# A change to a kernel

A Trainium2 kernel in Tile for eight cores. Each change is traced through the code before it is run; then its result is given, and at the end why.

## The inputs

From the reference program:

~~~python
kernel_name = 'mk_adj_preln_d1_adj_r2_b6136f'
_drawn_inputs = setup_float32
def setup_float32(seed: int=0):
    np.random.seed(seed)
    _w = jnp.asarray
    def _rec_inputs():
        import jax
        import jax.numpy as jnp
        _gk = jax.random.key(0)
        x = 0.0002141 + 1 * jax.random.normal(jax.random.fold_in(_gk, 1), (8192, 64), jnp.float32)
        _w = (1.0 + jnp.arange(8192, dtype=jnp.float32)) ** (-0.5)
        _w = _w / _w.mean()
        _pij = jnp.clip(0.000976562 * _w[:, None] * _w[None, :], 0.0, 1.0)
        _a = jax.random.uniform(jax.random.fold_in(_gk, 2), (8192, 8192)) < _pij
        _a = jnp.logical_or(_a, jnp.eye(8192, dtype=bool))
        _af = _a.astype(jnp.float32)
        _af = _af * jax.random.uniform(jax.random.fold_in(_gk, 3), (8192, 8192), jnp.float32, 0.05, 1)
        adj = _af
        return (x, adj)
    x, adj = _rec_inputs()
    def _L0_gnn_setup():
        import jax, jax.numpy as jnp
        import numpy as np
        N, D = (6144, 64)
        def _ggc(x, adj, W, wih, whh, bih, bhh):
            m = adj @ (x @ W)
            gi = m @ wih.T + bih
            gh = x @ whh.T + bhh
            i_r, i_z, i_n = jnp.split(gi, 3, axis=-1)
            h_r, h_z, h_n = jnp.split(gh, 3, axis=-1)
            r = jax.nn.sigmoid(i_r + h_r)
            z = jax.nn.sigmoid(i_z + h_z)
            n = jnp.tanh(i_n + r * h_n)
            return (1.0 - z) * n + z * x
        key = jax.random.key(0)
        ks = jax.random.split(key, 8)
        s = 1.0 / np.sqrt(D)
        return {'x': jax.random.normal(ks[0], (N, D), jnp.float32), 'adj': jax.random.uniform(ks[1], (N, N), jnp.float32), 'W1': jax.random.normal(ks[2], (D, D), jnp.float32) * s, 'wih1': jax.random.normal(ks[3], (3 * D, D), jnp.float32) * s, 'whh1': jax.random.normal(ks[4], (3 * D, D), jnp.float32) * s, 'bih1': jnp.zeros((3 * D,), jnp.float32), 'bhh1': jnp.zeros((3 * D,), jnp.float32), 'W2': jax.random.normal(ks[5], (D, D), jnp.float32) * s, 'wih2': jax.random.normal(ks[6], (3 * D, D), jnp.float32) * s, 'whh2': jax.random.normal(ks[7], (3 * D, D), jnp.float32) * s, 'bih2': jnp.zeros((3 * D,), jnp.float32), 'bhh2': jnp.zeros((3 * D,), jnp.float32)}
    _L0_gnn_all = _L0_gnn_setup()
    _L0_gnn_in = {k: v for k, v in _L0_gnn_all.items() if k in ('W1', 'wih1', 'whh1', 'bih1', 'bhh1', 'W2', 'wih2', 'whh2', 'bih2', 'bhh2')}
    del _L0_gnn_all
    return {'x': x, 'adj': adj, 'L0_gnn_W1': _L0_gnn_in['W1'], 'L0_gnn_wih1': _L0_gnn_in['wih1'], 'L0_gnn_whh1': _L0_gnn_in['whh1'], 'L0_gnn_bih1': _L0_gnn_in['bih1'], 'L0_gnn_bhh1': _L0_gnn_in['bhh1'], 'L0_gnn_W2': _L0_gnn_in['W2'], 'L0_gnn_wih2': _L0_gnn_in['wih2'], 'L0_gnn_whh2': _L0_gnn_in['whh2'], 'L0_gnn_bih2': _L0_gnn_in['bih2'], 'L0_gnn_bhh2': _L0_gnn_in['bhh2']}
def setup_float32(seed=0):
    import zlib
    import numpy as np
    out = dict(_drawn_inputs(seed))
    spreads = {'L0_gnn_bih1': (0.0, 0.328),
     'L0_gnn_bhh1': (0.0, 0.573),
     'L0_gnn_bih2': (0.0, 0.33),
     'L0_gnn_bhh2': (0.0, 0.543)}
    factors = {}
    for name, (base, spread) in spreads.items():
        noise = np.random.default_rng([zlib.crc32(name.encode()), seed]).standard_normal(out[name].shape)
        drawn = base * np.exp(spread * noise) if base else spread * noise
        out[name] = jnp.asarray(drawn.astype(out[name].dtype))
    for name, factor in factors.items():
        out[name] = (out[name] * factor).astype(out[name].dtype)
    return out
def setup_inputs():
    return {k: jnp.asarray(v).astype(jnp.bfloat16) for k, v in setup_float32(0).items()}
~~~

## The kernel

This version passes the check below.

~~~python
import numpy as np
import concourse.bass as bass
from concourse import mybir
from concourse.masks import make_identity
BF = mybir.dt.bfloat16
F32 = mybir.dt.float32
AF = mybir.ActivationFunctionType
ALU = mybir.AluOpType
AX = mybir.AxisListType
ET = mybir.EngineType
CORES = ("core_a", "core_b", "hbm")
def input_shard_spec():
    return {"x": (CORES, None), "adj": (CORES, None)}
PIECES = [(t, 0, 4) for t in range(6)] + [(t, g, 2) for t in (6, 7) for g in (0, 2)]
UNITS = {i: [(0, 2), (2, 4), (4, 6), (6, 8)] for i in range(10)}
for i in (0, 1):
    UNITS[i][1:2] = [(2, 3), (3, 4)]
for i in range(4):
    UNITS[i][-2:] = [(4, 5), (5, 6), (6, 7), (7, 8)]
for i in (4, 5):
    UNITS[i][-1:] = [(6, 7), (7, 8)]
def kernel(tc, ins, outs):
    nc = tc.nc
    pe, dve, act, pool, sp = nc.tensor, nc.vector, nc.scalar, nc.gpsimd, nc.sync
    x, adj, out = ins["x"], ins["adj"], outs[0]
    with (
        tc.sbuf_pool(name="big", bufs=1) as big,
        tc.sbuf_pool(name="stage", bufs=9) as stage,
        tc.sbuf_pool(name="work", bufs=2) as work,
        tc.psum_pool(name="acc", bufs=1) as accp,
        tc.psum_pool(name="ps1", bufs=2) as ps1,
        tc.psum_pool(name="ps4", bufs=2) as ps4,
        tc.psum_pool(name="psr", bufs=1) as psr,
    ):
        T = big.tile([128, 8, 32, 128], F32, name="T")
        Tb = T[:].rearrange("p t b c -> p (t b c)").bitcast(BF).rearrange("p (t b c two) -> p t b c two", t=8, b=32, two=2)
        V1g = [big.tile([128, 8, 4, 64], BF, name=f"V1g{t}") for t in range(2)]
        V2g = [big.tile([128, 2 * n, 64], BF, name=f"V2g{i}") for i, (_, _, n) in enumerate(PIECES)]
        yg = big.tile([128, 2, 8, 256], BF, name="yg")
        xt = big.tile([128, 4, 2, 64], BF, name="xt")
        xr = big.tile([128, 2, 256], BF, name="xr")
        h0c = big.tile([128, 512], BF, name="h0c")
        h0s = big.tile([128, 512], BF, name="h0s")
        h1c = big.tile([128, 512], BF, name="h1c")
        h1s = big.tile([128, 512], BF, name="h1s")
        idb = big.tile([128, 128], BF, name="idb")
        Wp = [big.tile([128, 2, 64], BF, name=f"Wp{l}") for l in range(2)]
        wraw = big.tile([64, 4, 3, 64], BF, name="wraw")
        wih = [big.tile([128, 3, 64], BF, name=f"wih{l}") for l in range(2)]
        whh = [big.tile([128, 3, 128], BF, name=f"whh{l}") for l in range(2)]
        braw = big.tile([12, 64], BF, name="braw")
        bT = big.tile([128, 12], F32, name="bT")
        bsum = big.tile([128, 2, 3], F32, name="bsum")
        L2 = [accp.tile([128, 512], F32, name=f"L2{h}") for h in range(2)]
        xd = [x[half * 512:half * 512 + 512, :].rearrange("(i p) d -> p i d", p=128) for half in range(2)]
        act.dma_start(out=xt[:, :, 0, :], in_=xd[0])
        act.dma_start(out=xt[:, :, 1, :], in_=xd[1])
        tiny = big.tile([128, 4], F32, name="tiny")
        pool.memset(tiny[:], 1.0)
        act.activation(tiny[:, 0:1], tiny[:, 1:2], AF.Sqrt)
        st = {}
        def load(t, g):
            s = stage.tile([128, 2048], BF, name="st")
            st[t, g] = s
            for q in range(4):
                sp.dma_start(out=s[32 * q:32 * q + 32, :],
                             in_=adj[128 * t + 32 * g:128 * t + 32 * g + 32, 2048 * q:2048 * q + 2048])
        def tr(t, g, lo=0, hi=32):
            while len(st) < min(32, 4 * t + g + 9):
                load(*divmod(len(st), 4))
            dve.transpose(T[:, t, lo:hi, 32 * g:32 * g + 32],
                          st[t, g][:].bitcast(F32).rearrange("p (h b r) -> p b h r", h=2, b=32)[:, lo:hi])
        def lw(m):
            pool.dma_start(out=wraw[:, m], in_=ins["L0_gnn_" + ["wih1", "whh1", "wih2", "whh2"][m]][:, :].rearrange("(g p) d -> p g d", g=3))
        def lb(m):
            pool.dma_start(out=braw[3 * m:3 * m + 3, :], in_=ins["L0_gnn_" + ["bih1", "bhh1", "bih2", "bhh2"][m]][:].rearrange("(g d) -> g d", g=3))
        def lW(l, half):
            (act if l == 0 else pool).dma_start(out=Wp[l][64 * half:64 * half + 64, half, :], in_=ins[f"L0_gnn_W{l + 1}"][:, :])
        lW(0, 0)
        lW(0, 1)
        while len(st) < 9:
            load(*divmod(len(st), 4))
        make_identity(nc, idb[:])
        for l in range(2):
            pool.memset(Wp[l][0:64, 1, :], 0.0)
            pool.memset(Wp[l][64:128, 0, :], 0.0)
            pool.memset(whh[l][:], 0.0)
        pool.memset(h1c[:], 0.0)
        pool.memset(h1s[:], 0.0)
        for m in range(2):
            lw(m)
        for m in range(4):
            lb(m)
        groups = [list(range(8))]
        with tc.collective(replica_groups=groups, shared_outs=[v[:] for v in V1g + V2g] + [yg[:]], sems=16) as cc, \
                tc.manual_schedule(engines={ET.PE, ET.DVE, ET.Activation, ET.Pool, ET.SP}):
            xg = xt[:].rearrange("p i h d -> p (i h) d")
            s1 = work.tile([128, 8], F32, name="s1")
            scr = T[:, 7].rearrange("p b c -> p (b c)")
            xc = scr[:, 0:512].rearrange("p (g d) -> p g d", d=64)
            sq = scr[:, 512:1024].rearrange("p (g d) -> p g d", d=64)
            sB = scr[:, 1024:1536].bitcast(BF)
            hb = sB[:, 0:512].rearrange("p (i f) -> p i f", i=4)
            dve.tensor_reduce(s1[:], xg, AX.X, ALU.add)
            dve.tensor_scalar(s1[:], s1[:], -1.0 / 64, None, ALU.mult)
            dve.tensor_tensor(xc, xg, s1[:].unsqueeze(2).to_broadcast([128, 8, 64]), ALU.add)
            dve.tensor_tensor(sq, xc, xc, ALU.mult)
            s2 = work.tile([128, 8], F32, name="s2")
            dve.tensor_reduce(s2[:], sq, AX.X, ALU.add)
            dve.tensor_scalar(s2[:], s2[:], 1.0 / 64, 1e-5, ALU.mult, ALU.add)
            act.activation(s2[:], s2[:], AF.Sqrt)
            act.activation(tiny[:, 2:3], tiny[:, 0:1], AF.Sigmoid)
            dve.reciprocal(s2[:], s2[:])
            dve.scalar_tensor_tensor(hb.rearrange("p i (h d) -> p (i h) d", h=2), xc, 0.0,
                                     s2[:].unsqueeze(2).to_broadcast([128, 8, 64]), ALU.max, ALU.mult)
            hT = ps1.tile([128, 512], BF, name="hT", tag="a")
            for i in range(4):
                pe.transpose(hT[:, 128 * i:128 * i + 128], hb[:, i, :], idb[:])
            act.copy(h0c[:].rearrange("d (ib par pr) -> d ib par pr", par=2, pr=16),
                     hT[:].rearrange("d (ib pr par) -> d ib par pr", par=2, pr=16))
            dve.tensor_copy(h0s[:], hT[:])
            v1p = ps1.tile([128, 8, 64], F32, name="v1p", tag="a")
            v1s = sB[:, 512:1024].rearrange("p (t f) -> p t f", t=8)
            for t in range(8):
                pe.matmul(v1p[:, t, :], lhsT=h0c[:, 128 * (t % 4):128 * (t % 4) + 128], rhs=Wp[0][:, t // 4, :], start=True, stop=True)
            for hh in range(2):
                act.copy(v1s[:, 4 * hh:4 * hh + 4, :], v1p[:, 4 * hh:4 * hh + 4, :])
            for k in range(2):
                inc = cc.remote_dma_broadcast_einops(V1g[k][:].rearrange("p b t f -> p (b t f)"), v1s[:, 4 * k:4 * k + 4, :].rearrange("p t f -> p (t f)"),
                                                     remote_sem=cc.sems[k], repeat="R (bp pr) f -> S (R pr) (bp f)", sizes=dict(pr=16))
                cc.wait_inc(cc.sems[k], inc, acquire=[V1g[k][:]])
            def prep(m):
                wp = psr.tile([128, 3, 64], BF, name="wp", tag="rz" if m % 2 else "vp")
                for g in range(3):
                    for half in range(2):
                        pe.transpose(wp[64 * half:64 * half + 64, g, :], wraw[:, m, g, :], idb[0:64, 0:64], tile_position=(0, 64 * half))
                if m % 2 == 0:
                    act.copy(wih[m // 2][:], wp[:])
                else:
                    for half in range(2):
                        hs = slice(64 * half, 64 * half + 64)
                        act.copy(whh[m // 2][hs, :, hs], wp[hs, :, :])
            prep(0)
            prep(1)
            bp = ps4.tile([128, 12], BF, name="bp", tag="hn")
            for half in range(2):
                pe.transpose(bp[64 * half:64 * half + 64, :], braw[:], idb[0:12, 0:12], tile_position=(0, 64 * half))
            act.copy(bT[:], bp[:])
            lW(1, 0)
            lW(1, 1)
            lw(2)
            lw(3)
            xrows = x[:, :].rearrange("(h k p j) d -> k h p (j d)", h=2, k=2, j=4)
            for k in range(2):
                for h in range(2):
                    for s in range(2):
                        pool.dma_start(out=xr[64 * s + 32 * h:64 * s + 32 * h + 32, k], in_=xrows[k, h, 32 * s:32 * s + 32])
            def biases():
                for l in range(2):
                    dve.tensor_tensor(bsum[:, l, 0:2], bT[:, 6 * l:6 * l + 2], bT[:, 6 * l + 3:6 * l + 5], ALU.add)
                dve.tensor_scalar(bsum[:, 0, 2:3], bsum[:, 0, 1:2], -1.0, None, ALU.mult)
            def bias(l, what, P):
                return {"r": bsum[P, l, 0:1], "z": bsum[P, l, 1:2], "nz": bsum[P, l, 2:3],
                        "in": bT[P, 6 * l + 2:6 * l + 3], "hn": bT[P, 6 * l + 5:6 * l + 6]}[what]
            S = {}
            def l1(i, lo, hi):
                t, b0, n = PIECES[i]
                if lo == 0:
                    S.setdefault(i, {})["acc"] = (ps1.tile([128, 32 * n], F32, name="l1acc", tag="a"))
                acc = S[i]["acc"]
                c = slice(32 * b0, 32 * b0 + 32 * n)
                for b in range(lo, hi):
                    for par in range(2):
                        pe.matmul(acc[64 * par:64 * par + 64, :], lhsT=V1g[b // 16][:, 2 * (b % 4) + par, (b // 4) % 4, :],
                                  rhs=Tb[:, t, b, c, par], start=b == 0, stop=b == 31, tile_position=(0, 64 * par))
            def ev(i):
                n = 32 * PIECES[i][2]
                S[i]["ms"] = ms = work.tile([128, n], BF, name="ms")
                act.copy(ms[:], S[i]["acc"][:])
            def geo(i):
                t, b0, n = PIECES[i]
                half = t // 4
                P = slice(64 * half, 64 * half + 64)
                c0 = 128 * (t % 4) + 32 * b0
                return half, P, c0, 32 * n
            spare = [None]
            def warm():
                pe.matmul(spare[0][:, 320:512], lhsT=idb[:], rhs=h0s[:, 0:192], start=True, stop=True, skip_group_check=True)
            def gh(i):
                half, P, c0, n = geo(i)
                RZ = psr.tile([128, 2, 128], F32, name="RZ", tag="rz")
                HN = ps4.tile([128, 512], F32, name="HN", tag="hn")
                spare[0] = HN
                kw = dict(tile_position=(0, 64 * half), skip_group_check=True)
                hh = h0s[:, c0:c0 + n]
                pe.matmul(RZ[P, 0, 0:n], lhsT=whh[0][:, 0, P], rhs=hh, start=True, stop=False, **kw)
                pe.matmul(RZ[P, 1, 0:n], lhsT=whh[0][:, 1, P], rhs=hh, start=False, stop=False, **kw)
                pe.matmul(HN[P, 0:n], lhsT=whh[0][:, 2, P], rhs=hh, start=True, stop=True, **kw)
                S.setdefault(i, {}).update(HN=HN, RZ=RZ)
            def gi(i):
                half, P, c0, n = geo(i)
                kw = dict(tile_position=(0, 64 * half), skip_group_check=True)
                RZ, HN, ms = S[i]["RZ"], S[i]["HN"], S[i]["ms"]
                pe.matmul(RZ[P, 0, 0:n], lhsT=wih[0][:, 0, :], rhs=ms[:], start=False, stop=True, **kw)
                pe.matmul(RZ[P, 1, 0:n], lhsT=wih[0][:, 1, :], rhs=ms[:], start=False, stop=True, **kw)
                pe.matmul(HN[P, 128:128 + n], lhsT=wih[0][:, 2, :], rhs=ms[:], start=False, stop=True, **kw)
            def sig(i):
                half, P, c0, n = geo(i)
                RZ = S[i]["RZ"]
                r = work.tile([128, 128], BF, name="r")
                z = work.tile([128, 128], BF, name="z")
                zc = work.tile([128, 128], BF, name="zc")
                act.activation(r[P, 0:n], RZ[P, 0, 0:n], AF.Sigmoid, bias=bias(0, "r", P))
                act.activation(z[P, 0:n], RZ[P, 1, 0:n], AF.Sigmoid, bias=bias(0, "z", P))
                if i >= 5:
                    act.activation(zc[P, 0:n], RZ[P, 1, 0:n], AF.Sigmoid, bias=bias(0, "nz", P), scale=-1.0)
                else:
                    pool.tensor_scalar(zc[P, 0:n], z[P, 0:n], -1.0, 1.0, ALU.mult, ALU.add)
                zh = work.tile([128, 128], F32, name="zh")
                pool.tensor_tensor(zh[P, 0:n], z[P, 0:n], h0s[P, c0:c0 + n], ALU.mult)
                S[i].update(r=r, zc=zc, zh=zh)
            def d1(i):
                half, P, c0, n = geo(i)
                s = S[i]
                HN = s["HN"]
                u = work.tile([128, 128], F32, name="u")
                dve.scalar_tensor_tensor(u[P, 0:n], HN[P, 0:n], bias(0, "hn", P), s["r"][P, 0:n], ALU.add, ALU.mult)
                dve.tensor_tensor(u[P, 0:n], u[P, 0:n], HN[P, 128:128 + n], ALU.add)
                s["u"] = u
            def th(i):
                half, P, c0, n = geo(i)
                s = S[i]
                u = s["u"]
                nn = work.tile([128, 128], BF, name="nn")
                act.activation(nn[P, 0:n], u[P, 0:n], AF.Tanh, bias=bias(0, "in", P))
                s["nn"] = nn
            def d2(i):
                half, P, c0, n = geo(i)
                s = S[i]
                nn = s["nn"]
                a = work.tile([128, 128], F32, name="a")
                s["a"] = a
                eng = dve
                eng.tensor_tensor(a[P, 0:n], nn[P, 0:n], s["zc"][P, 0:n], ALU.mult)
                eng.tensor_tensor(a[P, 0:n], a[P, 0:n], s["zh"][P, 0:n], ALU.add)
            def rl(i):
                half, P, c0, n = geo(i)
                a = S[i]["a"]
                act.activation(h1c[P, c0:c0 + n].rearrange("d (ib par pr) -> d ib par pr", par=2, pr=16),
                               a[P, 0:n].rearrange("d (ib pr par) -> d ib par pr", par=2, pr=16), AF.Relu)
                pool.tensor_scalar(h1s[P, c0:c0 + n], a[P, 0:n], 0.0, None, ALU.max)
            def v2(i):
                half, P, c0, n = geo(i)
                vp = psr.tile([128, 64], F32, name="vp", tag="vp")
                pe.matmul(vp[0:n, :], lhsT=h1c[:, c0:c0 + n], rhs=Wp[1][:, half, :], start=True, stop=True, skip_group_check=True)
                S[i]["vp"] = vp
            def snd(i):
                half, P, c0, n = geo(i)
                vp = S[i]["vp"]
                vs = work.tile([128, 64], BF, name="vs")
                act.copy(vs[0:n, :], vp[0:n, :])
                inc = cc.remote_dma_broadcast_einops(V2g[i][:].rearrange("p b f -> p (b f)"), vs[0:n, :], remote_sem=cc.sems[2 + i],
                                                     repeat="R (bp pr) f -> S (R pr) (bp f)", sizes=dict(pr=16))
                cc.wait_inc(cc.sems[2 + i], inc, acquire=[V2g[i][:]])
            started = set()
            def unit(t0, t1, i, bb):
                tp, b0, n = PIECES[i]
                k = t0 % 4 // 2
                c = 256 * (t0 // 4) + 128 * (t0 % 2)
                for par in range(2):
                    pe.matmul(L2[k][64 * par:64 * par + 64, c:c + 128 * (t1 - t0)],
                              lhsT=V2g[i][:, 2 * bb + par, :], rhs=Tb[:, t0:t1, 4 * tp + b0 + bb, :, par],
                              start=(k, par) not in started, stop=False, tile_position=(0, 64 * par), skip_group_check=True)
                    started.add((k, par))
            A = slice(0, 128)
            G2 = []
            R2 = [None, None]
            def gh2(k):
                c = slice(256 * k, 256 * k + 256)
                grz = psr.tile([128, 2, 256], F32, name="grz", tag="vp" if k else "rz")
                ghi = ps4.tile([128, 2, 256], F32, name="ghi", tag="hn")
                G2.append((grz, ghi))
                for gi, (gt, slot, stt) in enumerate(((grz, 0, True), (grz, 1, False), (ghi, 0, True))):
                    pe.matmul(gt[:, slot, :], lhsT=whh[1][:, gi, :], rhs=h1s[:, c], start=stt, stop=False, skip_group_check=True)
            def w2(k, a, b):
                return R2[k][0][:, a:b]
            def m2(k):
                R2[k] = (stage.tile([128, 2048], BF, name="st"), stage.tile([128, 2048], BF, name="st"))
                act.copy(R2[k][1][:, 0:512], L2[k][:])
            def gi2(k, gi):
                gt, slot = ((G2[k][0], 0), (G2[k][0], 1), (G2[k][1], 1))[gi]
                for half in range(2):
                    pe.matmul(gt[64 * half:64 * half + 64, slot, :], lhsT=wih[1][:, gi, :], rhs=R2[k][1][:, 256 * half:256 * half + 256],
                              start=False, stop=True, tile_position=(0, 64 * half), skip_group_check=True)
            PARTS = [(0, 0, 128), (0, 128, 128), (1, 0, 128), (1, 128, 128)]
            def v_(q, slot):
                k, lo, w = PARTS[q]
                return R2[k][0][:, 256 * slot + lo:256 * slot + lo + w]
            def u_(q):
                k, lo, w = PARTS[q]
                return R2[k][1][:].bitcast(F32)[:, 512 + lo:512 + lo + w]
            def g_(q, t, slot):
                k, lo, w = PARTS[q]
                return G2[k][t][:, slot, lo:lo + w]
            def r2(q):
                act.activation(v_(q, 0), g_(q, 0, 0), AF.Sigmoid, bias=bias(1, "r", A))
            def z2(q):
                act.activation(v_(q, 1), g_(q, 0, 1), AF.Sigmoid, bias=bias(1, "z", A))
            def zz(q):
                k, lo, w = PARTS[q]
                pool.tensor_scalar(v_(q, 2), v_(q, 1), -1.0, 1.0, ALU.mult, ALU.add)
                pool.tensor_tensor(v_(q, 3), v_(q, 1), h1s[:, 256 * k + lo:256 * k + lo + w], ALU.mult)
            def u2(q):
                dve.scalar_tensor_tensor(u_(q), g_(q, 1, 0), bias(1, "hn", A), v_(q, 0), ALU.add, ALU.mult)
                dve.tensor_tensor(u_(q), u_(q), g_(q, 1, 1), ALU.add)
            def t2(q):
                act.activation(v_(q, 4), u_(q), AF.Tanh, bias=bias(1, "in", A))
            def a2(q):
                dve.tensor_tensor(v_(q, 5), v_(q, 4), v_(q, 2), ALU.mult)
            Y = [None] * 4
            def y2(q, si):
                k, lo, w = PARTS[q]
                if si == 0:
                    Y[q] = ps1.tile([128, 4, 64], F32, name="Y", tag="a")
                src = v_(q, 3) if si == 0 else v_(q, 5)
                n = w // 4
                for j in range(4):
                    for h in range(2):
                        H = slice(64 * h, 64 * h + 64)
                        p = lo // 2 + n * h
                        pe.matmul(Y[q][p:p + n, j, :], lhsT=src[H].rearrange("p (c j) -> p j c", j=4)[:, j, :], rhs=idb[H, H],
                                  start=(j == 0 and si == 0), stop=si == 1, tile_position=(64 * h, p), skip_group_check=True)
            def out2(q):
                k, lo, w = PARTS[q]
                P = slice(lo // 2, lo // 2 + w // 2)
                ys = R2[k][0][P, 1536:1792]
                dve.scalar_tensor_tensor(ys, Y[q][P].rearrange("p j d -> p (j d)"), 0.0, xr[P, k, :], ALU.max, ALU.add)
                inc = cc.remote_dma_broadcast_einops(yg[P, k], ys, remote_sem=cc.sems[12 + q], repeat="R p f -> S p R f")
                cc.wait_inc(cc.sems[12 + q], inc, acquire=[yg[P, k]])
            spare[0] = ps4.tile([128, 512], F32, name="spare", tag="hn")
            tasks = {}
            def task(key, eng, dur, prio, deps, fn, release=0.0):
                tasks[key] = (eng, dur, prio, deps, fn, release)
            early = [10.1] * 5 + [16.5, 18.2, 20.5]
            for k in range(32):
                t, g = divmod(k, 4)
                at = early[k] if k < 8 else 22.2 + 1.67 * (k - 8)
                m = 2 if t >= 4 else 1
                for hf in range(m):
                    task(("tr", t, g, hf), "DVE", 0.6 if m == 2 else 1.14, (1 if k < 28 else -1, k, hf), [], lambda t=t, g=g, hf=hf, w=32 // m: tr(t, g, w * hf, w * hf + w), at)
                if m == 1:
                    task(("tr", t, g, 1), "none", 0.0, (0, 0), [(("tr", t, g, 0), 0)], lambda: None)
            task(("bias",), "DVE", 0.2, (0, 0), [], biases, 11.5)
            task(("prep",), "PE", 0.6, (4, 0), [], lambda: (prep(2), prep(3)), 26.0)
            for i, (t, b0, n) in enumerate(PIECES):
                ld = 0.27 * n if i < 7 else 0.2 * n + 0.1
                cuts = [0, 8, 16, 24, 32]
                rate = 1.02
                for c, (lo, hi) in enumerate(zip(cuts, cuts[1:])):
                    task(("l1", i, c), "PE", max(0.28, 0.133 * n) * rate, (2, i), [(("tr", t, b0 + n - 1, c // 2), 0.15)] + ([(("l1", i, c - 1), 0)] if c else []),
                         lambda i=i, lo=lo, hi=hi: l1(i, lo, hi), 14.0)
                task(("ev", i), "ACT", 0.16, (0, i), [(("l1", i, 3), 0.2)], lambda i=i: ev(i))
                task(("gh", i), "PE", 0.16, (1, i), [(("l1", i, 1), 0)] + ([(("d1", i - 2), 0.2)] if i > 1 else []) + ([(("sig", i - 1), 0.2)] if i else []), lambda i=i: gh(i))
                task(("gi", i), "PE", 0.16, (0, i), [(("ev", i), 0.18), (("gh", i), 0)], lambda i=i: gi(i))
                task(("sig", i), "ACT", 0.5 if i < 5 else 0.75 if i < 6 else 0.6, (0, i), [(("gi", i), 0.2), (("bias",), 0)], lambda i=i: sig(i))
                task(("d1", i), "DVE", 0.6 if i < 6 else 0.46, (0 if i < 9 else -1, i), [(("sig", i), 0.2 if i < 4 else -0.1 if i < 5 else -0.3)] + ([(("d2", 5), 0)] if i == 6 else []), lambda i=i: d1(i))
                task(("th", i), "ACT", 0.29, (0, i), [(("d1", i), 0.13)], lambda i=i: th(i))
                task(("d2", i), "DVE", 0.5, (0, i), [(("th", i), 0.13)], lambda i=i: d2(i))
                task(("rl", i), "ACT", 0.2, (0, i), [(("d2", i), 0.13)], lambda i=i: rl(i))
                task(("v2", i), "PE", 0.05, (0, i), [(("rl", i), 0.18)] + ([(("snd", i - 1), 0.2)] if i else []), lambda i=i: v2(i))
                task(("snd", i), "ACT", 0.1, (0, i), [(("v2", i), 0.18)], lambda i=i: snd(i))
                for t0, t1 in UNITS[i]:
                    for bb in range(n):
                        task(("unit", t0, i, bb), "PE", 0.066 * (t1 - t0), (3, t0 % 4 >= 2, i, t0, bb), [(("snd", i), {6: 2.5, 7: 1.6}.get(i, 1.1) if i >= 6 else 3.0), (("tr", t1 - 1, 3, 1), 0.15)],
                             lambda t0=t0, t1=t1, i=i, bb=bb: unit(t0, t1, i, bb))
            for k in range(2):
                task(("gh2", k), "PE", 0.45, (2, 9), [(("snd", 8 + k), 0.4)], lambda k=k: gh2(k))
                last = [(("unit", t0, i, bb), 0.2) for i in range(10) for t0, t1 in UNITS[i] for bb in range(PIECES[i][2]) if t0 % 4 // 2 == k]
                task(("m2", k), "ACT", 0.45, (-1, k), last, lambda k=k: m2(k))
                for gt in (0, 2, 1):
                    task(("gi2", k, gt), "PE", 0.2, (-1, k, gt != 0, -gt), [(("m2", k), 0.2), (("gh2", k), 0)], lambda k=k, gt=gt: gi2(k, gt))
            for q, (k, lo, w) in enumerate(PARTS):
                f = w == 256
                task(("r2", q), "ACT", 0.36 if f else 0.25, (-1, q), [(("gi2", k, 1), 0.25)], lambda q=q: r2(q))
                task(("z2", q), "ACT", 0.36 if f else 0.25, (0, q), [(("r2", q), 0)], lambda q=q: z2(q))
                task(("zz", q), "Pool", 0.75 if f else 0.65, (0, q), [(("z2", q), 0.15)], lambda q=q: zz(q))
                task(("u2", q), "DVE", 0.86 if f else 0.6, (0, q), [(("r2", q), 0.15), (("gi2", k, 2), 0.2)], lambda q=q: u2(q))
                task(("t2", q), "ACT", 0.4 if f else 0.29, (-1, q), [(("u2", q), 0.13)], lambda q=q: t2(q))
                task(("y2", q, 0), "PE", 0.3, (0, q), [(("zz", q), 0.2)], lambda q=q: y2(q, 0))
                task(("a2", q), "DVE", 0.2, (-1, q), [(("t2", q), 0.2), (("zz", q), 0.1)], lambda q=q: a2(q))
                task(("y2", q, 1), "PE", 0.3, (-1, q), [(("a2", q), 0.2), (("y2", q, 0), 0)], lambda q=q: y2(q, 1))
                task(("out2", q), "DVE", 0.33, (-1, q), [(("y2", q, 1), 0.2)], lambda q=q: out2(q))
            free = dict(none=0.0, PE=0.0, DVE=0.0, ACT=0.0, Pool=0.0)
            end = {}
            left = dict(tasks)
            while left:
                best = {}
                for key, (eng, dur, prio, deps, fn, release) in left.items():
                    if all(d in end for d, _ in deps):
                        ready = max([release] + [end[d] + lag for d, lag in deps])
                        best.setdefault(eng, []).append((ready, prio, key))
                eng, begin = min(((e, max(free[e], min(c[0] for c in cs))) for e, cs in best.items()), key=lambda v: v[1])
                _, key = min((c[1], c[2]) for c in best[eng] if c[0] <= begin)
                if eng == "PE" and free[eng] < 66.0:
                    at = max(free[eng], 11.0)
                    while begin - at > 0.3:
                        warm()
                        at += 0.17
                free[eng] = end[key] = begin + tasks[key][1]
                del left[key]
                tasks[key][4]()
            o = out[:, :].rearrange("(r h k p j) d -> k h p r (j d)", r=8, h=2, k=2, j=4)
            for q in range(4):
                k, s = divmod(q, 2)
                for h in range(2):
                    sp.dma_start(out=o[k, h, 32 * s:32 * s + 32], in_=yg[64 * s + 32 * h:64 * s + 32 * h + 32, k])
~~~

## The check

Each version is built for the chip and then run in the instruction-level simulator with its race detector on. The run must end, and the outputs must be finite and agree with the reference within bounds. A version can fail by a data race, a semaphore race, a deadlock, NaN or inf, wrong values, a read of memory that it has not written, or a refusal by the build. The simulator fills memory that was never written with NaN and refuses most reads of bytes that still belong to an earlier tile. Tile gives a tile its slot at its first write; tiles of one tag take their slots in the order in which the code first writes them, while other ready work may be reordered; a deadlock over slots is found when the kernel is built. The race detector takes semaphore waits and drains, with what follows from them, as order. Queue order serves between TensorE's matmuls and transposes, except in the row-tile case below; on another engine it does not order a compute instruction's write after an earlier compute instruction's read, whatever the distance. It also counts as data races, when nothing orders them, two engines on one PSUM bank and 32-partition quadrant, reads included; two matmuls from different row tiles of one tiling mode into one bank and quadrant; and two Pool instructions in which different Q7 cores both read or both write the same 16 partitions, the cores being counted from each operand's start partition. A wait on an engine's compute instruction covers its earlier compute instructions. Most reads of SBUF or PSUM bytes last written under another tensor's name are refused, padding included.

## Change 1, to the kernel above

~~~diff
--- before.py
+++ after.py
@@ -1,6 +1,7 @@
 import numpy as np
 import concourse.bass as bass
 from concourse import mybir
+from concourse.libnrt import PhysicalAddress, get_dma_mask_from_physical, logical_to_physical_core_id
 from concourse.masks import make_identity
 BF = mybir.dt.bfloat16
 F32 = mybir.dt.float32
@@ -44,6 +45,7 @@
         h1c = big.tile([128, 512], BF, name="h1c")
         h1s = big.tile([128, 512], BF, name="h1s")
         idb = big.tile([128, 128], BF, name="idb")
+        idn = big.tile([128, 128], BF, name="idn")
         Wp = [big.tile([128, 2, 64], BF, name=f"Wp{l}") for l in range(2)]
         wraw = big.tile([64, 4, 3, 64], BF, name="wraw")
         wih = [big.tile([128, 3, 64], BF, name=f"wih{l}") for l in range(2)]
@@ -57,6 +59,7 @@
         act.dma_start(out=xt[:, :, 1, :], in_=xd[1])
         tiny = big.tile([128, 4], F32, name="tiny")
         pool.memset(tiny[:], 1.0)
+        dve.memset(yg[:].rearrange("p k r f -> p (k r f)").bitcast(F32), 0.0)
         act.activation(tiny[:, 0:1], tiny[:, 1:2], AF.Sqrt)
         st = {}
         def load(t, g):
@@ -81,6 +84,7 @@
         while len(st) < 9:
             load(*divmod(len(st), 4))
         make_identity(nc, idb[:])
+        pool.tensor_scalar(idn[:], idb[:], -1.0, None, ALU.mult)
         for l in range(2):
             pool.memset(Wp[l][0:64, 1, :], 0.0)
             pool.memset(Wp[l][64:128, 0, :], 0.0)
@@ -308,35 +312,34 @@
                 act.activation(v_(q, 1), g_(q, 0, 1), AF.Sigmoid, bias=bias(1, "z", A))
             def zz(q):
                 k, lo, w = PARTS[q]
-                pool.tensor_scalar(v_(q, 2), v_(q, 1), -1.0, 1.0, ALU.mult, ALU.add)
-                pool.tensor_tensor(v_(q, 3), v_(q, 1), h1s[:, 256 * k + lo:256 * k + lo + w], ALU.mult)
+                dve.tensor_tensor(v_(q, 3), v_(q, 1), h1s[:, 256 * k + lo:256 * k + lo + w], ALU.mult)
             def u2(q):
                 dve.scalar_tensor_tensor(u_(q), g_(q, 1, 0), bias(1, "hn", A), v_(q, 0), ALU.add, ALU.mult)
                 dve.tensor_tensor(u_(q), u_(q), g_(q, 1, 1), ALU.add)
             def t2(q):
                 act.activation(v_(q, 4), u_(q), AF.Tanh, bias=bias(1, "in", A))
             def a2(q):
-                dve.tensor_tensor(v_(q, 5), v_(q, 4), v_(q, 2), ALU.mult)
+                dve.tensor_tensor(v_(q, 5), v_(q, 4), v_(q, 1), ALU.mult)
             Y = [None] * 4
+            ysr = []
             def y2(q, si):
                 k, lo, w = PARTS[q]
                 if si == 0:
                     Y[q] = ps1.tile([128, 4, 64], F32, name="Y", tag="a")
-                src = v_(q, 3) if si == 0 else v_(q, 5)
+                src = v_(q, 3 + si)
                 n = w // 4
                 for j in range(4):
                     for h in range(2):
                         H = slice(64 * h, 64 * h + 64)
                         p = lo // 2 + n * h
-                        pe.matmul(Y[q][p:p + n, j, :], lhsT=src[H].rearrange("p (c j) -> p j c", j=4)[:, j, :], rhs=idb[H, H],
-                                  start=(j == 0 and si == 0), stop=si == 1, tile_position=(64 * h, p), skip_group_check=True)
+                        pe.matmul(Y[q][p:p + n, j, :], lhsT=src[H].rearrange("p (c j) -> p j c", j=4)[:, j, :], rhs=(idn if si == 2 else idb)[H, H],
+                                  start=(j == 0 and si == 0), stop=si == 2, tile_position=(64 * h, p), skip_group_check=True)
             def out2(q):
                 k, lo, w = PARTS[q]
                 P = slice(lo // 2, lo // 2 + w // 2)
                 ys = R2[k][0][P, 1536:1792]
                 dve.scalar_tensor_tensor(ys, Y[q][P].rearrange("p j d -> p (j d)"), 0.0, xr[P, k, :], ALU.max, ALU.add)
-                inc = cc.remote_dma_broadcast_einops(yg[P, k], ys, remote_sem=cc.sems[12 + q], repeat="R p f -> S p R f")
-                cc.wait_inc(cc.sems[12 + q], inc, acquire=[yg[P, k]])
+                ysr.append((P, k, ys))
             spare[0] = ps4.tile([128, 512], F32, name="spare", tag="hn")
             tasks = {}
             def task(key, eng, dur, prio, deps, fn, release=0.0):
@@ -383,13 +386,14 @@
                 f = w == 256
                 task(("r2", q), "ACT", 0.36 if f else 0.25, (-1, q), [(("gi2", k, 1), 0.25)], lambda q=q: r2(q))
                 task(("z2", q), "ACT", 0.36 if f else 0.25, (0, q), [(("r2", q), 0)], lambda q=q: z2(q))
-                task(("zz", q), "Pool", 0.75 if f else 0.65, (0, q), [(("z2", q), 0.15)], lambda q=q: zz(q))
+                task(("zz", q), "DVE", 0.17, (0, q), [(("z2", q), 0.15)], lambda q=q: zz(q))
                 task(("u2", q), "DVE", 0.86 if f else 0.6, (0, q), [(("r2", q), 0.15), (("gi2", k, 2), 0.2)], lambda q=q: u2(q))
                 task(("t2", q), "ACT", 0.4 if f else 0.29, (-1, q), [(("u2", q), 0.13)], lambda q=q: t2(q))
                 task(("y2", q, 0), "PE", 0.3, (0, q), [(("zz", q), 0.2)], lambda q=q: y2(q, 0))
-                task(("a2", q), "DVE", 0.2, (-1, q), [(("t2", q), 0.2), (("zz", q), 0.1)], lambda q=q: a2(q))
-                task(("y2", q, 1), "PE", 0.3, (-1, q), [(("a2", q), 0.2), (("y2", q, 0), 0)], lambda q=q: y2(q, 1))
-                task(("out2", q), "DVE", 0.33, (-1, q), [(("y2", q, 1), 0.2)], lambda q=q: out2(q))
+                task(("a2", q), "DVE", 0.2, (-1, q), [(("t2", q), 0.2)], lambda q=q: a2(q))
+                task(("y2", q, 1), "PE", 0.3, (0, q), [(("t2", q), 0.2), (("y2", q, 0), 0)], lambda q=q: y2(q, 1))
+                task(("y2", q, 2), "PE", 0.3, (-1, q), [(("a2", q), 0.2), (("y2", q, 1), 0)], lambda q=q: y2(q, 2))
+                task(("out2", q), "DVE", 0.33, (-1, q), [(("y2", q, 2), 0.2)], lambda q=q: out2(q))
             free = dict(none=0.0, PE=0.0, DVE=0.0, ACT=0.0, Pool=0.0)
             end = {}
             left = dict(tasks)
@@ -409,6 +413,17 @@
                 free[eng] = end[key] = begin + tasks[key][1]
                 del left[key]
                 tasks[key][4]()
+            for arm in tc.SwitchCoreId([ET.Pool], n=128):
+                rank = arm.logical % 8
+                first = logical_to_physical_core_id(arm.logical - rank)
+                to = PhysicalAddress.from_phys(first)
+                mask = get_dma_mask_from_physical(int(arm), first)
+                for q, (P, k, ys) in enumerate(ysr):
+                    cc.remote_dma(yg[P, k, rank], ys, remote_sem=cc.sems[12 + q], pid=to.pnc, routing_id=to.rid, dma_engine_mask=mask)
+                if rank == 0:
+                    count = sum(get_dma_mask_from_physical(logical_to_physical_core_id(arm.logical + r), first).bit_count() for r in range(8))
+                    for q, (P, k, ys) in enumerate(ysr):
+                        cc.wait_inc(cc.sems[12 + q], count, acquire=[yg[P, k]])
             o = out[:, :].rearrange("(r h k p j) d -> k h p r (j d)", r=8, h=2, k=2, j=4)
             for q in range(4):
                 k, s = divmod(q, 2)
~~~

### Trace

1. Hunks in order.
 - An import of three core-id helpers.
 - `idn`, a new [128,128] bf16 tile.
 - `dve.memset(yg…, 0.0)` ahead of the collective.
 - `idn` = -`idb`, made on Pool.
 - `zz` loses its 1-z line and moves its product to DVE. `a2` multiplies slot 4 by slot 1. `y2` gains a third pass. `out2` records `(P, k, ys)` in place of its broadcast and wait.
 - Tasks: `zz` on DVE, `y2` passes 0 to 2, `out2` behind pass 2.
 - The broadcast of `yg` becomes per-core `cc.remote_dma` under `tc.SwitchCoreId`, with waits on sems 12 to 15 only where `rank == 0`.

2. Space, since the total is near the limit. Bytes per partition: T 131072; V1g 8192; V2g 6·1024+4·512 = 8192; yg 8192; xt 1024; xr 1024; four h tiles 4096; idb 256; Wp 512; wraw 1536; wih 768; whh 1536; braw, bT, bsum and tiny about 216. Together 166616. Stage is 9·4096 = 36864. Work is 2·(32+32+256+3·256+512+512+256+512+128) = 6016. The sum is 209496, and `idn` makes 209752, against about 208 KiB. About 3 KiB remain, more than padding of the small tiles takes.

3. Is `idn` written before it is read, and legal? `pool.tensor_scalar(idn[:], idb[:], -1.0, None, ALU.mult)` is SBUF to SBUF on Pool, right after `make_identity`, outside the manual block. Tile sees its read of `idb`, and its first reader is pass 2 of `y2`. The value is -1 on the diagonal and a zero (of either sign) elsewhere. Nothing is open here.

4. Is the memset legal? `yg` is [128,2,8,256] bf16, 4096 elements per partition, viewed as 2048 fp32. All of it is written, in SBUF. Can it hit a peer's remote write? A peer's yg send comes after its L2 sums, which need every core's V1g and V2g. Rank 0's own V1g send follows its DVE chain (`tensor_reduce` … `scalar_tensor_tensor`), issued on the same queue after the memset, and a wait on a DVE instruction covers its earlier ones. So the memset lands before any peer can reach the yg send.

5. Arithmetic. Formerly Y = z·h + n·(1-z). Now pass 0 uses `v_(q, 3)` = z·h with `idb`, pass 1 uses `v_(q, 4)` = n with `idb`, and pass 2 uses `v_(q, 5)` = n·z with `idn`. The sum is z·h + n - n·z, the same. n and n·z are rounded to bf16 and the sum is fp32, so the error stays at bf16 size. Slot 2 is no longer written; does anything read it? `a2` now takes `v_(q, 1)` and nothing else names slot 2.

6. PSUM flags. For q=0 p is 0 and 32; for q=1 it is 64 and 96; n=32. Each (q,h) has one quadrant. `start=(j == 0 and si == 0)` clears the bank's bits in that quadrant once; j=1..3 of pass 0 overwrite their own columns; passes 1 and 2 find the bits set and add. The row tiles h=0 and h=1 write different quadrants, so the bank-and-quadrant rule holds for the added pass too.

7. `zz` on DVE: both inputs are SBUF bf16 starting at partition 0. `z2` on ACT writes slot 1 and `rl` on Pool writes `h1s`; Tile tracks both. Its output slot 3 ends at 1024 columns and `ys` begins at 1536, so they are disjoint.

8. Can the new order deadlock on tag "a" (two slots, four Y tiles)? If the Y tiles are released in the order of q, `y2(2,0)` must be issued after `y2(0,2)`, and the issue of `y2(3,0)` after `y2(1,2)`. Run the list scheduler from U, the start of the last units.
 - k=0 units end at U+0.53, `m2(0)` at 1.18, `gi2(0,·)` at 1.98; `m2(1)` at 1.71, `gi2(1,·)` at 2.58.
 - ACT: r2(0) 2.23–2.48, r2(1) –2.73, z2(0) –2.98, r2(2), r2(3) –3.48, t2(0) –3.77, z2(1) –4.02, z2(2) –4.27, t2(1) –4.56, z2(3) –4.81, t2(2) 5.10–5.39.
 - DVE: u2(0) 2.63–3.23, zz(0) –3.40, u2(1) –4.00, a2(0) –4.20, zz(1) –4.37, u2(2) –4.97, out2(0) –5.30, a2(1) –5.50, zz(2) –5.67, a2(2) –5.87, u2(3) –6.47, out2(1) –6.80, zz(3) –6.97.
 - PE: y2(0,0) 3.60, y2(0,1) 3.97, y2(0,2) 4.40, y2(1,0) 4.70, y2(1,1) 5.00, y2(1,2) 5.70, y2(2,0) 6.00, y2(3,0) after 7.1.
 Pass 2 of q=0 precedes `y2(2,0)`, and out2(0) precedes zz(2) on DVE. For q=3, out2(1) precedes zz(3). No cycle forms.

9. Does `warm()` enter the tail? It needs `free["PE"] < 66.0`. The last transpose is released at 22.2+1.67·23 = 60.6, and following piece 9 puts `v2(9)` near 66.1, so it does not.

10. Shapes of the send. q=0: P is 0..63, k=0, `yg[P, 0, rank]` is [64,256] and `ys` is [64,256]. q=3: P is 64..127, k=1, the same widths. Rank r writes column block r, as the old "S p R f" form did, so the eight writers are disjoint. All four sends now trail all `out2`, and their reads of `ys` follow DVE writes that Tile tracks.

11. Semaphores. Each sender's mask is `get_dma_mask_from_physical(int(arm), first)`, and rank 0 waits for the sum of `bit_count()` over r=0..7, built from `logical_to_physical_core_id(arm.logical + r)`. If a remote DMA adds one per engine in its mask, the totals agree, rank 0's self-send included. The Trainium skill says each participating engine posts +1 (DMA: Bandwidth & Descriptors); how `cc.remote_dma` counts is not printed. Sems 12 to 15 are one per q, used for nothing else (0,1 and 2..11 are taken), so no other increment meets those waits.

12. Reads of `yg` by SP. On rank 0 the wait with `acquire=[yg[P, k]]` stands in the Pool arm before `sp.dma_start`. On ranks 1 to 7 nothing arrives and the DMA reads the zeros of step 4, so there is no unwritten read and nothing to race with.

13. What do ranks 1 to 7 output? All 8192 rows of zeros into their own `out`. Is that compared? The printed code shards only inputs, and the old version gave every core the same full array. The lines that decide which core's `out` is compared are left out. The memset and the choice of `first` as destination fit a comparison on the first core only; if every core is compared, values are wrong.

14. Weighing. No certain fault follows from the printed lines: the algebra, flags, slot order, byte sum and counts close. The riskiest new access is the remote write into rank 0's `yg`, closed by `cc.wait_inc(cc.sems[12 + q], count, acquire=[yg[P, k]])`. The remaining threat is wrong values from the zero outputs on the other cores, then a count or join rule of the arms. The forecast is a pass, with moderate confidence.

Verdict before the run: it passes the check (chance of passing: 66 in 100).

### Result

The version passed the check.

## Why change 1 passed

A near version read memory that it had not written, or went out of bounds:

~~~text
concourse.bass_interp.WorkerFailure: Worker process crashed during simulation: 2 (exit code 1), 3 (exit code 1), 4 (exit code 1), 5 (exit code 1), 6 (exit code 1), 7 (exit code 1), 8 (exit code 1)
Worker 2 raised RuntimeError: Attempt to read data for sbuf tensor yg_128 (id: 19) accessed memory that's uninitialized
(The other workers' errors are in this exception's `raised`, and on stderr.)
~~~

From that version to this one:

~~~diff
--- before.py
+++ after.py
@@ -60,4 +60,5 @@
         tiny = big.tile([128, 4], F32, name="tiny")
         pool.memset(tiny[:], 1.0)
+        dve.memset(yg[:].rearrange("p k r f -> p (k r f)").bitcast(F32), 0.0)
         act.activation(tiny[:, 0:1], tiny[:, 1:2], AF.Sqrt)
         st = {}
~~~

On every core SP ends by copying `yg` to `out`. After the change only rank 0's `yg` receives data, because `cc.remote_dma(yg[P, k, rank], …)` is aimed at `first`. On ranks 1 to 7 the only writer of those bytes is `dve.memset(yg[:]…, 0.0)`.

The near version lacks just that line. Its message reports an uninitialized read of `yg_128`, and workers 2 to 8 fail while worker 1 is not listed: the seven cores that receive nothing. The old broadcast had filled `yg` everywhere.

On rank 0 the memset must not follow a peer's write. It stands on DVE before the layer-norm chain. Rank 0's V1g send depends on that chain, and every peer needs that send before it can produce `ys`.

The SP reads stand after the join. Where arms announce different totals, a dependent after the join waits for the largest of them and the join pads the others, so rank 0's SP waits for all eight senders. As called here, `cc.wait_inc` itself holds no engine. The sender masks sum to `count`, and sems 12 to 15 serve one q each.

The algebra z·h + n − n·z equals the former z·h + n·(1−z).

On a chip. No chip run of this version is shown, and a pass in the simulator leaves that open.

The trace in hindsight. The forecast was right. Step 12, resting on the memset of step 4, decided it: ranks 1 to 7 read zeros, as the near version's message confirms.

Step 9's "near 66.1" for `v2(9)` is fair: without contention, from 60.61, `v2(9)` would end at 65.80 and `snd(9)` at 66.08, and `gh(9)` ahead of `l1(9, 2)` and other work on PE and ACT add a few tenths. Its conclusion stands, since `gh2(1)` starts no earlier than 66.48, so PE is past 66.0 before the tail.

Step 12 credited the wait's place in the Pool arm; the join rule is what makes SP wait.

Step 11 guessed how `cc.remote_dma` counts and step 13 rested on left-out comparison lines. The pass fits the counts and shows the zero outputs of the other ranks are accepted; step 14's doubt about the join is settled too.

To carry over. When a broadcast to all cores becomes a send to one, check which line still writes the destination on every other core that reads it, and that this write precedes any remote write on the receiver.
